# A change to a kernel

A Trainium2 kernel in raw Bass. Each change is traced through the code before it is run; then its result is given, and at the end why.

## The inputs

From the reference program:

~~~python
kernel_name = 'mk_adj_preln_d2_adj_r2_a67b18'
~~~

The reference program's inputs, by name, type and shape:

~~~text
x: float32 [4096, 128]
adj: float32 [4096, 4096]
L0_gnn_embed: float32 [128, 128]
L0_gnn_layer: float32 [256, 128]
L0_gnn_embed_bias: float32 [128]
L0_gnn_layer_bias: float32 [128]
L1_gnn_beta1: float32 [1]
L1_gnn_beta2: float32 [1]
~~~

## The kernel

This version passes the check below. Parts that the changes do not touch are left out, as marked.

~~~python
import numpy as np
import concourse.bass as bass
# ... lines 3 to 9 stand in the diff
    N, F = out.shape
    P = 128
    NB = N // P
    CH = 512
    CB = CH // P
    NC = N // CH
    TB = 4
    NT = NB // TB
    SB = 2
    NS = NB // SB
    ER = 2
    LAG = 4
    AW = 2 * F + 1
    XP = 4
    EPS, MAX_TANH, LN_EPS, NORM_EPS, LEAK = 1e-7, 1.0 - 1e-6, 1e-5, 1e-12, 0.3
# ... lines 25 to 29 left out
    PW = F + 1
    HB = 2
    HW = HB * CH
    AR = 6
    WR = 3
    MR = 2
# ... lines 36 to 42 stand in the diff
            return ctx.enter_context(nc.sbuf_tensor(name, shape, dt))
        def sem(name):
            return ctx.enter_context(nc.semaphore(name))
        ring_all = sb("ring", [P, AR * TB * CH + max((NT - AR) * TB * CH, NB * PW)])
        ring = ring_all[:, 0:NT * TB * CH].rearrange("p (k b i) -> p k b i", k=NT, b=TB)
        mirror_sums = ring_all[:, AR * TB * CH:AR * TB * CH + NB * PW].rearrange("p (b w) -> p b w", w=PW)
        x_sb = sb("x_sb", [P, NB, F])
# ... lines 50 to 52 left out
        set1 = sb("set1", [P, 2 * NB * F + NB])
        v_sb = set1[:, 0:NB * F].rearrange("p (b f) -> p b f", f=F)
        h1_sb = set1[:, NB * F:2 * NB * F].rearrange("p (b f) -> p b f", f=F)
        set1_h = set1[:, :].bitcast(f16)
        src0_all = sb("src0", [P, NB * AW], f16)
        src0 = src0_all[:, :].rearrange("p (b w) -> p b w", w=AW)
        xt0 = sb("xt0", [F, 2, N], f16)
        src = [src0, set1_h[:, 2 * N:2 * N + NB * AW].rearrange("p (b w) -> p b w", w=AW)]
        xt = [xt0, set1_h[:, 0:2 * N].rearrange("p (s n) -> p s n", s=2)]
        work = sb("work", [P, (ER + LAG) * SB * CH])
        e_ring = work[:, 0:ER * SB * CH].rearrange("p (r n) -> p r n", r=ER)
        m_ring = work[:, ER * SB * CH:(ER + LAG) * SB * CH].rearrange("p (r n) -> p r n", r=LAG)
        values = [work[:, i * HW:(i + 1) * HW] for i in range(VR)]
        words = [work[:, (VR + i) * HW:(VR + i + 1) * HW] for i in range(2)] + [h_all[:, 0:HW]]
        turned = [h_all[:, (1 + i) * HW:(2 + i) * HW] for i in range(MR)]
        def halves(w):
# ... lines 69 to 75 stand in the diff
        col_sums = sb("col_sums", [P, 2, AW])
        mean_row = sb("mean_row", [P, F])
        t1 = sb("t1", [P, CB, F])
        t2 = sb("t2", [P, CB, F])
        t3 = sb("t3", [P, CB, F])
# ... lines 81 to 88 stand in the diff
        lb = sb("lb", [P, F])
        bsq = sb("bsq", [P, F])
        y2 = sb("y2", [P, 2])
# ... lines 92 to 100 left out
        sums_all = col_sums[:, 0, 0:PW]
        sums_left = col_sums[:, 1, 0:PW]
        tiny = sb("tiny", [P, P], b16)
        fin = sb("fin", [P, 2, 4, CB])
# ... lines 105 to 111 stand in the diff
        hh = sb("hh", [P, NB])
        zero = sb("zero", [P, CB])
# ... lines 114 to 116 left out
        mean_var = sb("mean_var", [P, NB, 2])
        ext = sb("ext", [P, NB])
# ... lines 119 to 130 stand in the diff
        xt_before_ps = xt_ps
        columns_ps = s_ps[:, 0, ds((SB - 1) * CH, CH)]
        columns = [t[:, :, :].rearrange("p b f -> p (b f)") for t in (t1, t2)]
# ... lines 134 to 144 stand in the diff
        tile_in = [sem(f"tile_in{k}") for k in range(NT)]
        agg_tiles = sem("agg_tiles")
        vec = sem("vec")
        asked = sem("asked")
# ... lines 149 to 160 stand in the diff
        v_ready = sem("v_ready")
        bias_part = sem("bias_part")
# ... lines 163 to 200 left out
        flushed = sem("flushed")
# ... lines 202 to 204 left out
        total_made = sem("total_made")
        inverse_made = sem("inverse_made")
        averaged = sem("averaged")
        leaked = sem("leaked")
        squared = sem("squared")
        row_step = sem("row_step")
        scale_made = sem("scale_made")
        src_hi = sem("src_hi")
        out_ready = sem("out_ready")
        stored = sem("stored")
        adj_tiles = adj_t.rearrange("t c p (b i) -> t c p b i", b=TB)
        x_v = x.rearrange("p (b f) -> p b f", f=F)
        out_v = out.rearrange("(b p) f -> p b f", p=P)
        adj_v = adj.rearrange("(b p) j -> b p j", p=P)
        def wait(eng, s, value):
            if not isinstance(value, int) or value > 0:
                eng.wait_ge(s, value)
# ... lines 222 to 230 left out
        half, rows_of, tile_of = [], [], []
# ... lines 232 to 243 left out
                        half.append(Half(la, a, b, h, len(half), off, off // 2 if b > a else None, la * NC + a,
                                         own_tile, own_tile + 1))
# ... lines 246 to 251 stand in the diff
        columns_before = {n: sum(m < n for m in turned_at) for n in turned_at}
        SUMS_AT = 2 * NC - 1
# ... lines 254 to 256 left out
        def at(n):
            return half[n] if 0 <= n < NH else None
        def blocks(r):
            return range(r * CB, (r + 1) * CB)
        def c_last(c):
            return isinstance(c, int) and c == NC - 1
        PAUSES = 12
        ASKS_CHUNK = 5
        ASKS_ROWS = (3, 1)
# ... lines 266 to 273 stand in the diff
            for k in range(NT):
                load(k, 0)
            with sp.Fori(1, NC) as c:
                for k in range(NT):
                    sp.wait_ge(agg_tiles, (c - 1) * NT + (k + 1))
                    load(k, c)
            def pair_tiles():
                for q, (k, c, _, _) in enumerate(tile_of):
                    if q < AR:
                        sp.wait_ge(agg_tiles, (NC - 1) * NT + (q + 1))
                    else:
                        _, _, own, mir = tile_of[q - AR]
                        if mir is None:
                            sp.wait_ge(own_made, own + 1)
                        else:
                            sp.wait_ge(mir_made, mir + 1)
                    sp.dma_start(ring[:, q % AR, :, :], adj_tiles[k, c, :, :, :])\
                        .then_inc(tile_in[q % AR], 16)
            def all_tiles():
                for la in range(2):
                    for k in range(NT):
                        if la == 0:
                            sp.wait_ge(agg_tiles, (NC - 1) * NT + (k + 1))
                        else:
                            sp.wait_ge(mask_done[0], (NC - 1) * NS + 2 * k + 2)
                        load(k, 0)
                    with sp.Fori(1, NC) as c:
                        for k in range(NT):
                            sp.wait_ge(mask_done[la], (c - 1) * NS + (2 * k + 2))
                            load(k, c)
            sp.wait_ge(flags, 1)
            with sp.If(sp.value_load(beta_big[0:1, 0:1]) == 0):
# ... lines 306 to 311 stand in the diff
            pool.memset(ones[:, :], 1.0).then_inc(consts_made, 1)
            pool.memset(ones_h[:, :], 1.0).then_inc(consts_made, 1)
            pool.memset(p_log[:, :], P_LOG).then_inc(consts_made, 1)
            pool.memset(tiny[:, :], TINY_SUM).then_inc(consts_made, 1)
            pool.wait_ge(consts_made, 5)
            pool.affine_select(out=ident[:, :], in_=ident[:, :], compare_op=ALU.not_equal, fill=1.0,
                               base=0, pattern=[[-1, P]], channel_multiplier=1).then_inc(consts_made, 1)
            pool.wait_ge(consts_made, 6)
            pool.memset(tiny[ds(QP, QP), :], 0.0).then_inc(consts_made, 1)
            pool.wait_ge(consts_made, 7)
            pool.wait_ge(h1_done, NC)
            pool.memset(src[0][:, :, 2 * F:AW], FS).then_inc(consts_made, 1)
            pool.wait_ge(xn_ready[0], NC)
            pool.wait_ge(agg_tiles, NC * NT)
            pool.memset(src[1][:, :, 2 * F:AW], FS).then_inc(consts_made, 1)
            pool.wait_ge(flags, 1)
            with pool.If(pool.value_load(beta_big[0:1, 0:1]) != 0):
                for la in range(2):
# ... lines 330 to 334 left out
                    pool.dma_start(adj_rows, adj_v[0, :, :]).then_inc(rows_in[la], 16)
                    with pool.Fori(1, NB) as b:
# ... lines 337 to 377 stand in the diff
                for b in range(CB):
                    nc.tensor.transpose(rows_ps[:, b, :], at_sb[:, ts(b, P)], ident[:, :])
                for b in range(CB):
                    last = nc.tensor.matmul(w_ps[:, b, :], at_sb[:, ts(b, P)], w2[:, :], start=True, stop=True)
# ... lines 382 to 386 left out
            def aggregate(c, parity, prev, prev2):
                agg = acc_ps[:, parity, :]
                for k in range(NT):
# ... lines 390 to 399 left out
                    if prev and k == 0:
                        pe.wait_ge(at_ready, c)
                        wait(pe, w_read, c - 1)
                        layer_product(w_ps, rows_ps)
# ... lines 404 to 409 stand in the diff
            aggregate(1, 1, True, False)
            with pe.Fori(1, NC // 2) as c2:
# ... lines 412 to 428 left out
            def scores(la, c, t):
                wait(pe, clamped[la], c * NS + (t - 1))
# ... lines 431 to 440 left out
            def weighted_sum(la, c, t):
                pe.wait_ge(pl_done[la], c * NS + (t + 1))
                if t == 0:
                    wait(pe, acc_out[la], c)
# ... lines 445 to 455 left out
            def row_maxima(la):
                def block_row(b):
                    for j in range(NC):
                        wait(pe, sm_read[la], b * NC + j)
# ... lines 460 to 491 left out
            def shifted_attention(la):
# ... lines 493 to 507 left out
                if la == 0:
                    pe.wait_ge(consts_made, 9)
# ... lines 510 to 519 left out
            def pair_scores(x):
                wait(pe, raised, x.n)
# ... lines 522 to 532 left out
            def turns(back):
                pe.wait_ge(lo_made, back.n + 1)
                wait(pe, mir_made, back.off)
# ... lines 536 to 539 left out
            def mirrored_sum(x):
                pe.wait_ge(mir_made, x.off + 1)
                wait(pe, flushed, x.pair)
# ... lines 543 to 545 left out
                for u in range(HB):
                    for ib in range(CB):
# ... lines 548 to 551 left out
                        nc.tensor.matmul(mir_ps[:, x.h, ds(u * PW, F)], w[:, WORD_HI, col], src[x.la][:, q, 0:F],
                                         start=False, stop=False)
# ... lines 554 to 566 stand in the diff
                for u in range(HB):
                    for ib in range(CB):
                        col, q = ds(u * CH + ib * P, P), x.b * CB + x.h * HB + u
                        opens = x.n == r.first and u == 0 and ib % 2 == 0
# ... lines 571 to 623 left out
            pe.wait_ge(consts_made, 8)
            with pe.If(pe.value_load(beta_big[0:1, 0:1]) == 0):
                pairs()
            with pe.Else():
                for la in range(2):
                    pe.wait_ge(consts_made, 8 + la)
                    shifted_attention(la)
        @block.scalar
        def _(act):
# ... lines 633 to 639 stand in the diff
                act.dma_start(dst, s).then_inc(weights_in, 16)
            asks = [0, 0]
            def on(func, dst, s, **kw):
                asks[1] += 1
                act.wait_ge(asked, asks[0] + asks[1])
                nc.scalar.activation(dst, s, func, **kw).then_inc(told, 1)
            def log_terms(z, plus, minus):
                on(ACT.Ln, plus, z, bias=1.0)
                on(ACT.Ln, minus, z, bias=1.0, scale=-1.0)
            def sm(i, w):
                return small[:, i, 0:w]
            def g_out(r):
# ... lines 652 to 680 stand in the diff
                nc.scalar.activation(xt[la][:, 0, ds(c * CH, CH)], ps, ACT.Copy).then_inc(xt_hi[la], 1)
            def row_lengths(c, rows_ps):
                act.wait_ge(w_done, c + 1)
                for b in range(CB):
                    last = nc.scalar.activation(unused[:, b, :], rows_ps[:, b, :], ACT.Square,
                                                accum_out=lengths[:, b:b + 1])
                last.then_inc(lengths_made, 1)
            def gnn_chunk(c, parity, first):
                act.wait_ge(agg_tiles, c * NT + NT)
                if first:
                    act.wait_ge(h1_copied, NC)
                else:
                    act.wait_ge(w_done, c)
                nc.scalar.activation(at_sb, acc_ps[:, parity, :], ACT.Copy).then_inc(at_ready, 1)
# ... lines 695 to 706 left out
            def chunk_squares():
                asked_for()
                for b in range(CB):
                    last = nc.scalar.activation(t3[:, b, :], t1[:, b, :], ACT.Square,
                                                accum_out=small[:, 2, CB + b:CB + b + 1])
                last.then_inc(told, 1)
            def chunk_relu(c):
# ... lines 714 to 718 left out
                for b in range(CB):
                    last = nc.scalar.activation(t3[:, b, :], t2[:, b, :], ACT.Square,
                                                accum_out=small[:, 2, CB + b:CB + b + 1])
# ... lines 722 to 844 left out
            def raise_scores(x):
                act.wait_ge(scored, x.n + 1)
                wait(act, own_added, x.n + 1 - VR)
                nc.scalar.activation(values[x.n % VR], score_ps, ACT.Exp, bias=beta_bias[:, x.la:x.la + 1],
                                     scale=beta_scale[:, x.la:x.la + 1]).then_inc(raised, 1)
# ... lines 850 to 863 left out
            def first_total(i):
                act.wait_ge(row_summed, i + 1)
                wait(act, inverse_made, i)
                nc.scalar.activation(sums_in.rearrange("p (k b) w -> p k (b w)", k=2), own_ps, ACT.Copy)\
                    .then_inc(total_made, 1)
            def row_averages(i):
                act.wait_ge(inverse_made, i + 1)
                for b in range(CB):
                    last = nc.scalar.activation(rows_x[i % 2][:, b, :], sums_in[:, b, 0:F], ACT.Copy,
                                                scale=fin[:, i % 2, 0, b:b + 1])
                last.then_inc(averaged, 1)
            def row_squares(i):
                act.wait_ge(leaked, i + 1)
                wait(act, xt_done[1], i - 1)
                for b in range(CB):
                    last = nc.scalar.activation(rows_n[i % 2][:, b, :], rows_x[i % 2][:, b, :], ACT.Square,
                                                accum_out=fin[:, i % 2, 1, b:b + 1])
# ... lines 881 to 883 left out
            def row_normalised(i):
                act.wait_ge(scale_made, i + 1)
                for b in range(CB):
                    last = nc.scalar.activation(rows_n[i % 2][:, b, :], rows_x[i % 2][:, b, :], ACT.Copy,
                                                scale=fin[:, i % 2, 2, b:b + 1])
                last.then_inc(xn_ready[1], 1)
            def columns_leave(n):
                la, c = turned_at[n]
                act.wait_ge(xt_done[la], c + 1)
                if la:
                    wait(act, xt_lo[1], c)
                nc.scalar.activation(columns[la], columns_ps, ACT.Copy).then_inc(columns_out, 1)
            def columns_high(n):
                la, c = turned_at[n]
                act.wait_ge(columns_out, columns_before[n] + 1)
                nc.scalar.activation(xt[la][:, 0, ds(c * CH, CH)], columns[la], ACT.Copy).then_inc(xt_hi[la], 1)
            def slot(n):
                if n % LAYER == SUMS_AT + 1:
# ... lines 902 to 905 left out
                    nc.scalar.activation(sums_all, sums_all_ps, ACT.Copy).then_inc(sums_copied, 1)
                    act.wait_ge(sums_copied, la + 1)
                    nc.scalar.activation(sums_parts, sums_all, ACT.Copy).then_inc(sums_split, 1)
# ... lines 909 to 912 left out
                first = x and x.off is not None and x.h == 1 and x.a == 0
# ... lines 914 to 917 left out
                if at(n):
                    raise_scores(at(n))
                if i is not None and first:
# ... lines 921 to 927 stand in the diff
                    row_squares(i)
                i = row_ending.get(n - 9)
                if i is not None and i < NC:
# ... lines 931 to 945 left out
        def _(dve):
# ... lines 947 to 956 left out
            def sm(i, w):
                return small[:, i, 0:w]
            def total(dst, s):
                step(V.tensor_reduce(dst, s, axis=AX.X, op=ALU.add))
            def inv_sqrt(y, v, t):
                step(V.tensor_scalar(y.bitcast(i32), v.bitcast(i32), 1, None, ALU.logical_shift_right))
                step(V.tensor_scalar(y.bitcast(i32), y.bitcast(i32), -1.0, float(0x5F3759DF), ALU.mult, ALU.add))
                for _ in range(3):
                    step(V.tensor_tensor(t, y, y, ALU.mult))
                    step(V.scalar_tensor_tensor(t, t, -0.5, v, ALU.mult, ALU.mult))
                    step(V.scalar_tensor_tensor(y, t, 1.5, y, ALU.add, ALU.mult))
# ... lines 968 to 991 left out
            def product_scalars(nw, c, gb, ww, y, w, meanwhile=None):
                z, th, den, al, xy, x2 = (sm(i, w) for i in (4, 5, 6, 11, 12, 13))
                step(V.tensor_tensor(z, nw, c, ALU.mult))
                ask(V.tensor_scalar(z, z, EPS, None, ALU.max))
                step(V.reciprocal(al, z))
                step(V.tensor_tensor(al, al, c, ALU.mult))
                if meanwhile:
                    meanwhile()
                answered()
                step(V.tensor_tensor(al, al, th, ALU.mult))
                V.tensor_tensor(xy, al, gb, ALU.mult)
                step(V.tensor_tensor(x2, al, al, ALU.mult))
                V.tensor_scalar(xy, xy, 2.0, 1.0, ALU.mult, ALU.add)
                step(V.tensor_tensor(x2, x2, ww, ALU.mult))
                step(V.scalar_tensor_tensor(den, x2, y, xy, ALU.mult, ALU.add))
                step(V.tensor_scalar(den, den, EPS, None, ALU.max))
                V.scalar_tensor_tensor(xy, xy, y, al, ALU.add, ALU.mult)
                step(V.reciprocal(den, den))
# ... lines 1010 to 1015 stand in the diff
                    ins = V.bn_stats(stats[:, b, :], x_sb[:, b, :])
                step(ins)
# ... lines 1018 to 1053 stand in the diff
            step(V.tensor_tensor(cross, cross, x2, ALU.mult))
            step(V.tensor_tensor(rr, rr, cross, ALU.add))
            norm(sm(0, NB), sm(1, NB), rr, EPS, NB)
# ... lines 1057 to 1059 left out
            V.tensor_scalar(scr_b[:, 0, :], eb[:, :], small[:, 13, 0:1], None, ALU.mult).then_inc(bias_part, 1)
            for b in range(NB):
                if b + 1 < NB:
# ... lines 1063 to 1069 stand in the diff
            step(V.tensor_scalar(beta_scale[:, :], beta[:, :], 1.0 / FS ** 2, None, ALU.mult))
            step(V.tensor_scalar(beta_bias[:, :], beta_abs[:, :], -1.0, P_LOG, ALU.mult, ALU.add))
            step(V.tensor_scalar(beta_sign[:, :], beta[:, :], 0.0, None, ALU.is_ge))
            step(V.tensor_scalar(beta_sign[:, :], beta_sign[:, :], 2.0, -1.0, ALU.mult, ALU.add))
# ... lines 1074 to 1083 left out
            def gnn_chunk(c, first):
                w_in = w_last_ps if c_last(c) else w_ps
                rows = ds(c * CB, CB)
                both, squares = slice(CB, 2 * CB), small[:, 2, 0:2 * CB]
# ... lines 1088 to 1100 left out
                for b in range(CB):
                    ins = V.scalar_tensor_tensor(t2[:, b, :], t1[:, b, :], 1.0, t1[:, b, :], ALU.mult, ALU.mult,
                                                 accum_out=small[:, 2, CB + b:CB + b + 1])
                step(ins)
                V.tensor_tensor(sm(7, CB), sm(7, CB), lengths, ALU.mult)
                for b in range(CB):
                    ins = V.scalar_tensor_tensor(t2[:, b, :], t1[:, b, :], 1.0, lb[:, :], ALU.mult, ALU.mult,
                                                 accum_out=small[:, 9, b:b + 1])
                step(ins)
                V.tensor_copy(sm(10, CB), small[:, 2, both]).then_inc(w_read, 1)
# ... lines 1111 to 1136 left out
                for b in range(CB):
                    ins = V.scalar_tensor_tensor(t3[:, b, :], t2[:, b, :], 0.0, t2[:, b, :], ALU.max, ALU.mult,
                                                 accum_out=small[:, 2, CB + b:CB + b + 1])
# ... lines 1140 to 1156 left out
            both, squares = slice(CB, 2 * CB), small[:, 2, 0:2 * CB]
# ... lines 1158 to 1374 left out
            def row_maxima(la):
                dve.wait_ge(xt_lo[la], NC)
                with dve.Fori(0, NB) as b:
                    dve.wait_ge(rows_in[la], b * 16 + 16)
                    for j in range(NC):
# ... lines 1380 to 1383 left out
                        V.scalar_tensor_tensor(t2[:, :, :].rearrange("p b f -> p (b f)"), s_ps[:, 0, 0:CH],
                                               beta_sign[:, la:la + 1], t1[:, :, :].rearrange("p b f -> p (b f)"),
                                               ALU.mult, ALU.add).then_inc(max_step[la], 1)
# ... lines 1387 to 1390 left out
                    V.tensor_reduce(ext[:, ds(b, 1)], ext8[:, :], axis=AX.X, op=ALU.max).then_inc(rows_used[la], 1)
# ... lines 1392 to 1395 left out
                V.tensor_copy(neg_t[:, :], s_ps[0:NB, 1, 0:P]).then_inc(neg_ready[la], 1)
# ... lines 1397 to 1421 left out
            def own_mask(x):
                dve.wait_ge(lo_made, x.n + 1)
                if x.h == 0:
                    tile_wait(dve, x.own_tile)
                V.scalar_tensor_tensor(values[x.n % VR], ring[:, x.own_tile % AR, ds(x.h * HB, HB), :]
                                       .rearrange("p b i -> p (b i)"), 0.0, words[x.n % WR],
                                       ALU.is_gt, ALU.mult).then_inc(own_made, 1)
            def mirrored_mask(x):
                dve.wait_ge(mir_turned, x.off + 1)
                wait(dve, mir_added, x.off + 1 - MR)
# ... lines 1432 to 1436 left out
            def flush(x):
                dve.wait_ge(mir_added, x.off + 1)
                wait(dve, flushed, x.pair)
                kept = mirror_sums[:, ds(x.b * CB, CB), :].rearrange("p (k b) w -> p k (b w)", k=2)
                V.tensor_tensor(kept, kept, mir_ps, ALU.add).then_inc(flushed, 1)
            def row_total(i):
                r = rows_of[i]
                both = sums_in.rearrange("p (k b) w -> p k (b w)", k=2)
# ... lines 1445 to 1454 stand in the diff
                V.scalar_tensor_tensor(t, t, LEAK, t, ALU.mult, ALU.max).then_inc(leaked, 1)
                if r.la == 1:
                    dve.wait_ge(leaked, i + 1)
                    q = ds(r.a * CB, CB)
                    V.tensor_tensor(x_sb[:, q, :], x_sb[:, q, :], t, ALU.add).then_inc(out_ready, 1)
# ... lines 1460 to 1501 left out
            def slot(n):
# ... lines 1503 to 1513 left out
                if i is not None and rows_of[i].a == 0:
                    row_total(i)
                if x:
                    own_mask(x)
                if n - 1 in turned_at:
# ... lines 1519 to 1525 stand in the diff
                    row_scale(i, 0)
                i = row_ending.get(n - 8)
                if i is not None and i < NC:
                    row_scale(i, 1)
                    low_rows(i)
            def between(i):
# ... lines 1532 to 1539 stand in the diff
            with dve.Else():
                for la in range(2):
                    shifted_attention(la)
def kernel(x, adj, L0_gnn_embed, L0_gnn_layer, L0_gnn_embed_bias, L0_gnn_layer_bias, L1_gnn_beta1, L1_gnn_beta2):
    import concourse.bacc as bacc
# ... lines 1545 to 1551 stand in the diff
    arrays = {f"in_{k}": np.ascontiguousarray(a) for k, a in arrays.items()}
    nc = bacc.Bacc("TRN2", target_bir_lowering=False, num_devices=1)
    args = [nc.dram_tensor(k, a.shape, mybir.dt.float32, kind="ExternalInput").ap() for k, a in arrays.items()]
# ... lines 1555 to 1557 left out
~~~

## The check

Each version is built for the chip and then run in the instruction-level simulator with its race detector on. The run must end, and the outputs must be finite and agree with the reference within bounds. A version can fail by a data race, a semaphore race, a deadlock, NaN or inf, wrong values, a read of memory that it has not written, or a refusal by the build. The simulator fills memory that was never written with NaN and refuses most reads of bytes that still belong to an earlier tile.

## Change 1, to the kernel above

~~~diff
--- before.py
+++ after.py
@@ -3,7 +3,7 @@
 import concourse.mybir as mybir
 from collections import namedtuple
 from contextlib import ExitStack
-def build(nc, x, adj, adj_t, embed, layer, embed_bias, layer_bias, beta1, beta2, out):
+def build(nc, x, x_t, adj, adj_t, embed, layer, embed_bias, layer_bias, beta1, beta2, out):
     f32, f16, b16, i32 = mybir.dt.float32, mybir.dt.float16, mybir.dt.bfloat16, mybir.dt.int32
     ACT, ALU, AX = mybir.ActivationFunctionType, mybir.AluOpType, mybir.AxisListType
     ts, ds = bass.ts, bass.ds
@@ -36,7 +36,8 @@
     VR = 4
     TINY_SUM = 2.0 ** -105
     QP = 32
-    WARM = 10
+    WARM = 30
+    EARLY_WARM = 4
     ctx = ExitStack()
     with ctx:
         def sb(name, shape, dt=f32):
@@ -69,7 +70,10 @@
             return w.bitcast(f16).rearrange("p (n s) -> p s n", s=2)
         WORD_LO, WORD_HI = 0, 1
         adj_rows = work[:, 0:N]
-        scr_a = work[:, 0:NB * F].rearrange("p (b f) -> p b f", f=F)
+        scr_a = work[:, 0:NB * PW].rearrange("p (b w) -> p b w", w=PW)
+        gb_sb = scr_a[:, :, F]
+        sq_sb = set1[:, 0:N]
+        xt_in_sb = xt0[:, :, :].rearrange("p s n -> p (s n)").bitcast(f32)
         scr_b = xt0[:, :, :].rearrange("p s n -> p (s n)").bitcast(f32)[:, 0:NB * F].rearrange("p (b f) -> p b f", f=F)
         accs = sb("accs", [P, CB, 2 * F])
         sums_in = accs[:, :, :].rearrange("p b w -> p (b w)")[:, 0:CB * PW].rearrange("p (b w) -> p b w", w=PW)
@@ -81,8 +85,10 @@
         rows_x, rows_n = ([t, h_all[:, (1 + MR) * HW + j * CB * F:(1 + MR) * HW + (j + 1) * CB * F]
                            .rearrange("p (b f) -> p b f", f=F)] for j, t in ((0, t1[:, :, :]), (1, t3[:, :, :])))
         at_sb = accs[:, :, :].rearrange("p b w -> p (b w)")[:, 0:CH]
+        centre = at_sb[:, 0:P]
         unused = accs[:, :, :].rearrange("p b w -> p (b w)")[:, CH:2 * CH].rearrange("p (b f) -> p b f", f=F)
-        w1 = sb("w1", [F, 2 * F])
+        w1 = sb("w1", [F, 2 * F + 1])
+        web = w1[:, F:F + 1]
         w2 = sb("w2", [F, F])
         sums_parts = w1[:, 0:F].bitcast(b16)[:, 0:PW]
         eb = sb("eb", [P, F])
@@ -105,7 +111,6 @@
         ident = sb("ident", [P, P])
         ones = sb("ones", [P, P])
         ht_sb = src0_all[:, 0:2 * N].bitcast(f32)
-        web = sb("web", [F, 1])
         ones_h = sb("ones_h", [P, P], f16)
         small = sb("small", [P, 16, NB])
         lengths = small[:, 11, NB // 2:NB // 2 + CB]
@@ -119,12 +124,12 @@
         ext8 = sb("ext8", [P, NC])
         s_ps = ctx.enter_context(nc.psum_tensor("s_ps", [P, 2, SB * CH], f32))
         acc_ps = ctx.enter_context(nc.psum_tensor("acc_ps", [P, CB, 512], f32))
-        g_ps = [s_ps[:, i, 0:CH].rearrange("p (b f) -> p b f", f=F) for i in range(2)]
+        g_ps = [s_ps[:, i, :].rearrange("p (k n) -> p k n", k=2)[:, :, 0:2 * PW] for i in range(2)]
         h1_ps = [s_ps[:, i // 2, ts(i % 2, CH)].rearrange("p (b f) -> p b f", f=F) for i in range(4)]
-        gb_ps = acc_ps[:, 0, 0:NB]
+        hh_ps = acc_ps[:, 0, 0:NB]
         w_ps = s_ps[:, 0, 0:CH].rearrange("p (b f) -> p b f", f=F)
         xt_ps = s_ps[:, 1, 0:CH]
-        ht_ps = [acc_ps[:, 2 + i, :] for i in range(2)]
+        ht_ps = [acc_ps[:, 1 + i, :] for i in range(3)]
         rows_ps = s_ps[:, 0, CH:2 * CH].rearrange("p (b f) -> p b f", f=F)
         rows_last_ps = acc_ps[:, 2, :].rearrange("p (b f) -> p b f", f=F)
         w_last_ps = acc_ps[:, 3, :].rearrange("p (b f) -> p b f", f=F)
@@ -134,11 +139,13 @@
         score_ps = s_ps[:, 0, :]
         turn_ps = s_ps[:, 1, :].rearrange("p (b j) -> p b j", b=CB)
         own_ps = acc_ps[:, 0:2, 0:2 * PW]
+        last_own_ps = g_ps[1]
         mir_ps = acc_ps[:, 2:4, 0:2 * PW]
         sums_all_ps = acc_ps[:, 0, 2 * PW:3 * PW]
         slot_ps = s_ps[:, 0, 0:CH]
         early_ps = acc_ps[:, 1, 0:AW]
         x_in = [sem(f"x_in{i}") for i in range(XP)]
+        xt_in = [sem(f"xt_in{i}") for i in range(XP)]
         embed_in = sem("embed_in")
         weights_in = sem("weights_in")
         consts_made = sem("consts_made")
@@ -149,12 +156,15 @@
         told = sem("told")
         flags = sem("flags")
         mean_made = sem("mean_made")
-        xs_ready = sem("xs_ready")
+        centre_made = sem("centre_made")
+        deviations_made = sem("deviations_made")
+        closing = sem("closing")
         web_made = sem("web_made")
         ht_done = sem("ht_done")
         ht_copied = sem("ht_copied")
         g_done = sem("g_done")
-        gb_done = sem("gb_done")
+        ht_squared = sem("ht_squared")
+        hh_done = sem("hh_done")
         h1_done = sem("h1_done")
         g_copied = sem("g_copied")
         h1_copied = sem("h1_copied")
@@ -246,6 +256,7 @@
         NH = len(half)
         LAYER = NH // 2
         NP = NC * (NC - 1) // 2
+        LAST_ROW = len(rows_of) - 1
         row_ending = {r.last: i for i, r in enumerate(rows_of)}
         LAST_CHUNK_AT = 12
         turned_at = {LAST_CHUNK_AT: (0, NC - 1), **{rows_of[a].last + (11 if a == 5 else 10): (1, a) for a in range(NC)}}
@@ -266,8 +277,15 @@
         block = ctx.enter_context(nc.Block())
         @block.sync
         def _(sp):
+            def x_columns(i):
+                sp.dma_start(xt_in_sb[:, ts(i, N // XP)], x_t[:, ts(i, N // XP)]).then_inc(xt_in[i], 16)
+            def x_rows(i):
+                sp.dma_start(x_sb[:, ts(i, NB // XP), :], x_v[:, ts(i, NB // XP), :]).then_inc(x_in[i], 16)
+            x_columns(0)
             for i in range(XP):
-                sp.dma_start(x_sb[:, ts(i, NB // XP), :], x_v[:, ts(i, NB // XP), :]).then_inc(x_in[i], 16)
+                if i + 1 < XP:
+                    x_columns(i + 1)
+                x_rows(i)
             sp.wait_ge(x_in[XP - 1], 16)
             def load(k, c):
                 sp.dma_start(ring[:, k, :, :], adj_tiles[k, c, :, :, :]).then_inc(tile_in[k], 16)
@@ -306,6 +324,8 @@
                 pair_tiles()
             with sp.Else():
                 all_tiles()
+            sp.wait_ge(out_ready, NC)
+            sp.dma_start(out_v[:, ds((NC - 1) * CB, CB), :], x_sb[:, ds((NC - 1) * CB, CB), :]).then_inc(stored, 16)
         @block.gpsimd
         def _(pool):
             pool.memset(ident[:, :], 0.0).then_inc(consts_made, 1)
@@ -337,41 +357,51 @@
                         pool.wait_ge(rows_used[la], b)
                         pool.dma_start(adj_rows, adj_v[ds(b, 1), :, :].rearrange("o p j -> p (o j)"))\
                             .then_inc(rows_in[la], 16)
-            with pool.Fori(0, NC) as c:
+            with pool.Fori(0, NC - 1) as c:
                 pool.wait_ge(out_ready, c + 1)
                 pool.dma_start(out_v[:, ds(c * CB, CB), :], x_sb[:, ds(c * CB, CB), :]).then_inc(stored, 16)
             pool.wait_ge(stored, 16 * NC)
         @block.tensor
         def _(pe):
             pe.wait_ge(consts_made, 6)
-            pe.wait_ge(embed_in, 16 * 2)
-            def h_transposes(r):
-                pe.wait_ge(xs_ready, r + 1)
-                wait(pe, ht_copied, r - 1)
-                for b in range(CB):
-                    last = nc.tensor.transpose(ht_ps[r % 2][:, ts(b, P)], scr_b[:, r * CB + b, :], ident[:, :])
-                last.then_inc(ht_done, 1)
-            h_transposes(0)
+            for _ in range(EARLY_WARM):
+                nc.tensor.matmul(acc_ps[:, 3, 0:P], ident[:, :], ident[:, :], start=True, stop=True)
+            pe.wait_ge(centre_made, 1)
+            def h_columns(r):
+                if r % 2 == 0:
+                    pe.wait_ge(xt_in[r // 2], 16)
+                wait(pe, ht_copied, r - 2)
+                nc.tensor.matmul(ht_ps[r % 3], centre, xt_in_sb[:, ts(r, CH)], start=True, stop=True)\
+                    .then_inc(ht_done, 1)
+            def h_lengths(r):
+                pe.wait_ge(ht_squared, r + 1)
+                for b in blocks(r):
+                    last = nc.tensor.matmul(hh_ps[:, b:b + 1], sq_sb[:, ts(b, P)], ones[:, 0:1], start=True, stop=True)
+                last.then_inc(hh_done, 1)
+            def products(r):
+                wait(pe, g_copied, r - 1)
+                for b in range(CB):
+                    last = nc.tensor.matmul(g_ps[r % 2][:, b // 2, ts(b % 2, PW)], ht_sb[:, ts(r * CB + b, P)],
+                                            w1[:, 0:PW], start=True, stop=True)
+                last.then_inc(g_done, 1)
+            h_columns(0)
+            h_columns(1)
             for r in range(NC):
-                if r + 1 < NC:
-                    h_transposes(r + 1)
-                pe.wait_ge(ht_copied, r + 1)
-                wait(pe, g_copied, r - 1)
-                for b in range(CB):
-                    last = nc.tensor.matmul(g_ps[r % 2][:, b, :], ht_sb[:, ts(r * CB + b, P)], w1[:, 0:F],
-                                            start=True, stop=True)
-                last.then_inc(g_done, 1)
-                if r == 0:
+                if r + 2 < NC:
+                    h_columns(r + 2)
+                h_lengths(r)
+                if r == 1:
                     pe.wait_ge(web_made, 1)
-                for b in blocks(r):
-                    last = nc.tensor.matmul(gb_ps[:, b:b + 1], ht_sb[:, ts(b, P)], web[:, :], start=True, stop=True)
-                last.then_inc(gb_done, 1)
+                if r % 2:
+                    products(r // 2)
+            for r in range(NC // 2, NC):
+                products(r)
             pe.wait_ge(weights_in, 16 * 5)
             pe.wait_ge(g_copied, NC)
             for r in range(NC):
                 wait(pe, h1_copied, r - 3)
                 for b in range(CB):
-                    last = nc.tensor.matmul(h1_ps[r % 4][:, b, :], ht_sb[:, ts(r * CB + b, P)], w1[:, F:2 * F],
+                    last = nc.tensor.matmul(h1_ps[r % 4][:, b, :], ht_sb[:, ts(r * CB + b, P)], w1[:, ds(PW, F)],
                                             start=True, stop=True)
                 last.then_inc(h1_done, 1)
             def layer_product(w_ps, rows_ps):
@@ -404,6 +434,7 @@
                     if prev2 and k == 3:
                         pe.wait_ge(xn_ready[0], c - 1)
                         transposes(0, xt_ps)
+            pe.wait_ge(closing, 1)
             for _ in range(WARM):
                 nc.tensor.matmul(acc_ps[:, 1, 0:P], ident[:, :], ht_sb[:, 0:P], start=True, stop=True)
             aggregate(0, 0, False, False)
@@ -554,13 +585,16 @@
                         last = nc.tensor.matmul(mir_ps[:, x.h, o], w[:, WORD_LO, col], src[x.la][:, q, F:AW],
                                                 start=False, stop=ib == CB - 1)
                 last.then_inc(mir_added, 1)
+            def own_of(i):
+                return last_own_ps if i == LAST_ROW else own_ps
             def own_sum(x):
                 r = rows_of[x.row]
                 pe.wait_ge(own_made, x.n + 1)
                 if x.n == LAYER:
                     pe.wait_ge(consts_made, 9)
-                if x.n == r.first:
+                if x.n == r.first and x.row != LAST_ROW:
                     wait(pe, total_made, x.row)
+                own_ps = own_of(x.row)
                 if x.n % LAYER == SUMS_AT - 2:
                     pe.wait_ge(sums_copied, x.la + 1)
                 w = halves(values[x.n % VR])
@@ -633,7 +667,7 @@
             act.dma_start(w1[:, 0:F], embed).then_inc(embed_in, 16)
             act.dma_start(eb[:, :], embed_bias.rearrange("(a f) -> a f", a=1).to_broadcast([P, F]))\
                 .then_inc(embed_in, 16)
-            for dst, s in ((w1[:, F:2 * F], layer[0:F, :]), (w2[:, :], layer[F:2 * F, :]),
+            for dst, s in ((w1[:, ds(PW, F)], layer[0:F, :]), (w2[:, :], layer[F:2 * F, :]),
                            (lb[:, :], layer_bias.rearrange("(a f) -> a f", a=1).to_broadcast([P, F])),
                            (beta[:, 0:1], beta1.rearrange("(a f) -> a f", a=1).to_broadcast([P, 1])),
                            (beta[:, 1:2], beta2.rearrange("(a f) -> a f", a=1).to_broadcast([P, 1]))):
@@ -652,29 +686,46 @@
                 act.wait_ge(g_done, r + 1)
                 for b in range(CB):
                     q = r * CB + b
-                    nc.scalar.activation(h1_sb[:, q, :], g_ps[r % 2][:, b, :], ACT.Square,
+                    nc.scalar.activation(h1_sb[:, q, :], g_ps[r % 2][:, b // 2, ds(b % 2 * PW, F)], ACT.Square,
                                          accum_out=small[:, 10, q:q + 1])
-                nc.scalar.activation(scr_a[:, ts(r, CB), :], g_ps[r % 2], ACT.Copy).then_inc(g_copied, 1)
+                nc.scalar.activation(scr_a[:, ts(r, CB), :].rearrange("p (k b) w -> p k (b w)", k=2), g_ps[r % 2],
+                                     ACT.Copy).then_inc(g_copied, 1)
             def h1_out(r):
                 act.wait_ge(h1_done, r + 1)
                 if r == 0:
                     act.wait_ge(g_copied, NC)
-                nc.scalar.activation(h1_sb[:, ts(r, CB), :], h1_ps[r % 4], ACT.Copy).then_inc(h1_copied, 1)
+                    act.wait_ge(deviations_made, 1)
+                for b in range(CB):
+                    q = r * CB + b
+                    last = nc.scalar.activation(h1_sb[:, q, :], h1_ps[r % 4][:, b, :], ACT.Copy, scale=ext[:, q:q + 1])
+                last.then_inc(h1_copied, 1)
             act.wait_ge(consts_made, 2)
             nc.scalar.activation(unused[:, 0, 0:1], ones[:, 0:1], ACT.Ln)
+            def h_out(r):
+                act.wait_ge(ht_done, r + 1)
+                nc.scalar.activation(ht_sb[:, ds(r * CH, CH)], ht_ps[r % 3], ACT.Relu).then_inc(ht_copied, 1)
+            def h_squares(r):
+                act.wait_ge(ht_copied, r + 1)
+                nc.scalar.activation(sq_sb[:, ds(r * CH, CH)], ht_sb[:, ds(r * CH, CH)], ACT.Square)\
+                    .then_inc(ht_squared, 1)
+            h_out(0)
             for r in range(NC):
-                act.wait_ge(ht_done, r + 1)
-                nc.scalar.activation(ht_sb[:, ds(r * CH, CH)], ht_ps[r % 2], ACT.Relu).then_inc(ht_copied, 1)
-                if r:
-                    g_out(r - 1)
+                if r + 1 < NC:
+                    h_out(r + 1)
+                h_squares(r)
+                if r % 2:
+                    g_out(r // 2)
+            for r in range(NC // 2, NC - 1):
+                g_out(r)
             log_terms(sm(4, NB), sm(5, NB), sm(6, NB))
             g_out(NC - 1)
+            for r in range(0, 3):
+                h1_out(r)
             on(ACT.Tanh, sm(5, NB), sm(4, NB))
-            for r in range(NC // 2):
+            for r in range(3, NC - 1):
                 h1_out(r)
             log_terms(sm(4, NB), sm(5, NB), sm(6, NB))
-            for r in range(NC // 2, NC):
-                h1_out(r)
+            h1_out(NC - 1)
             start = asks[1]
             def split_columns(la, c, ps):
                 act.wait_ge(xt_done[la], c + 1)
@@ -921,7 +972,7 @@
                     first_flush(x)
                 if at(n):
                     high_halves(at(n))
-                if i is not None:
+                if i is not None and i != LAST_ROW:
                     row_averages(i)
                 i = row_ending.get(n - 6)
                 if i is not None and i < NC:
@@ -1010,6 +1061,8 @@
                 V.tensor_scalar(x2, x2, -1.0, 1.0, ALU.mult, ALU.add)
                 step(V.tensor_tensor(xy, xy, den, ALU.mult))
                 step(V.tensor_tensor(x2, x2, den, ALU.mult))
+            dve.wait_ge(consts_made, 6)
+            V.tensor_scalar(centre, ident[:, :], -1.0 / F, None, ALU.add).then_inc(centre_made, 1)
             for i in range(XP):
                 dve.wait_ge(x_in[i], 16)
                 for b in range(i * NB // XP, (i + 1) * NB // XP):
@@ -1018,36 +1071,32 @@
                 V.memset(sm(0, NB), 0.0)
                 for b in range(i * NB // XP, (i + 1) * NB // XP):
                     ins = V.bn_aggr(mean_var[:, b, :], stats[:, b, :])
-            dve.wait_ge(embed_in, 16 * 2)
-            V.scalar_tensor_tensor(bsq[:, :], w1[:, 0:F], 1.0, eb[:, :], ALU.mult, ALU.mult,
-                                   accum_out=web[:, :]).then_inc(web_made, 1)
+                if i == 0:
+                    dve.wait_ge(embed_in, 16 * 2)
+                    V.scalar_tensor_tensor(bsq[:, :], w1[:, 0:F], 1.0, eb[:, :], ALU.mult, ALU.mult,
+                                           accum_out=web).then_inc(web_made, 1)
             step(ins)
-            step(V.tensor_scalar(sm(0, NB), mean_var[:, :, 1], LN_EPS, None, ALU.add))
-            inv_sqrt(sm(1, NB), sm(0, NB), sm(2, NB))
-            for r in range(NC):
-                for b in blocks(r):
-                    ins = V.tensor_scalar(scr_b[:, b, :], x_sb[:, b, :], mean_var[:, b, 0:1], small[:, 1, b:b + 1],
-                                          ALU.subtract, ALU.mult)
-                ins.then_inc(xs_ready, 1)
-            dve.wait_ge(xs_ready, NC)
             dve.wait_ge(weights_in, 16 * 5)
             for i, b in enumerate((eb, lb)):
                 dve.wait_ge(web_made, i + 1)
                 V.scalar_tensor_tensor(bsq[:, :], b[:, :], 1.0, b[:, :], ALU.mult, ALU.mult,
                                        accum_out=y2[:, i:i + 1]).then_inc(web_made, 1)
-            for b in range(NB):
-                ins = V.scalar_tensor_tensor(v_sb[:, b, :], scr_b[:, b, :], 0.0, scr_b[:, b, :],
-                                             ALU.max, ALU.mult, accum_out=hh[:, b:b + 1])
-            step(ins)
+            step(V.tensor_scalar(sm(0, NB), mean_var[:, :, 1], LN_EPS, None, ALU.add))
+            inv_sqrt(ext[:, :], sm(0, NB), sm(2, NB))
+            step(V.tensor_tensor(sm(3, NB), ext[:, :], ext[:, :], ALU.mult))
+            dve.wait_ge(hh_done, NC)
+            ins = V.tensor_tensor(hh[:, :], hh_ps, sm(3, NB), ALU.mult)
+            ins.then_inc(deviations_made, 1)
+            dve.wait_ge(deviations_made, 1)
             norm(sm(0, NB), sm(1, NB), hh[:, :], EPS, NB)
             atanh_over(sm(2, NB), sm(0, NB), sm(1, NB), NB)
+            step(V.tensor_tensor(sm(2, NB), sm(2, NB), ext[:, :], ALU.mult))
             dve.wait_ge(g_copied, NC)
             norm(sm(0, NB), sm(1, NB), sm(10, NB), EPS, NB)
-            dve.wait_ge(gb_done, NC)
-            product_scalars(sm(0, NB), sm(2, NB), gb_ps, sm(10, NB), y2[:, 0:1], NB)
+            product_scalars(sm(0, NB), sm(2, NB), gb_sb, sm(10, NB), y2[:, 0:1], NB)
             xy, x2, rr, cross = (sm(i, NB) for i in (12, 13, 3, 9))
-            V.tensor_tensor(rr, xy, xy, ALU.mult)
-            V.tensor_tensor(cross, xy, gb_ps, ALU.mult)
+            V.tensor_tensor(rr, xy, xy, ALU.mult).then_inc(closing, 1)
+            V.tensor_tensor(cross, xy, gb_sb, ALU.mult)
             step(V.tensor_scalar(sm(7, NB), x2, y2[:, 0:1], None, ALU.mult))
             V.tensor_tensor(rr, rr, sm(10, NB), ALU.mult)
             step(V.scalar_tensor_tensor(cross, cross, 2.0, sm(7, NB), ALU.mult, ALU.add))
@@ -1063,7 +1112,7 @@
                     V.tensor_scalar(scr_b[:, b + 1, :], eb[:, :], small[:, 13, b + 1:b + 2], None, ALU.mult)\
                         .then_inc(bias_part, 1)
                 dve.wait_ge(bias_part, b + 1)
-                V.scalar_tensor_tensor(v_sb[:, b, :], scr_a[:, b, :], small[:, 12, b:b + 1],
+                V.scalar_tensor_tensor(v_sb[:, b, :], scr_a[:, b, 0:F], small[:, 12, b:b + 1],
                                        scr_b[:, b, :], ALU.mult, ALU.add).then_inc(v_ready, 1)
             step(V.tensor_scalar(beta_nsign[:, :], beta[:, :], -1.0, None, ALU.mult))
             step(V.tensor_tensor(beta_abs[:, :], beta[:, :], beta_nsign[:, :], ALU.max))
@@ -1445,10 +1494,20 @@
                 if r.a:
                     dve.wait_ge(row_summed, i + 1)
                     dve.wait_ge(flushed, half[r.first].la * NP + r.a * NC - r.a * (r.a + 1) // 2)
-                    V.tensor_tensor(both, own_ps, mirror_sums[:, ds(r.a * CB, CB), :]
+                    V.tensor_tensor(both, last_own_ps if i == LAST_ROW else own_ps, mirror_sums[:, ds(r.a * CB, CB), :]
                                     .rearrange("p (k b) w -> p k (b w)", k=2), ALU.add).then_inc(total_made, 1)
                 dve.wait_ge(total_made, i + 1)
                 V.reciprocal(fin[:, i % 2, 0, :], sums_in[:, :, F]).then_inc(inverse_made, 1)
+            def last_row():
+                t, q = rows_x[LAST_ROW % 2], (NC - 1) * CB
+                sums = sums_in[:, :, 0:F]
+                V.scalar_tensor_tensor(t, sums, LEAK, sums, ALU.mult, ALU.max).then_inc(leaked, 1)
+                dve.wait_ge(leaked, LAST_ROW + 1)
+                dve.wait_ge(inverse_made, LAST_ROW + 1)
+                for b in range(CB):
+                    last = V.scalar_tensor_tensor(x_sb[:, q + b, :], t[:, b, :], fin[:, LAST_ROW % 2, 0, b:b + 1],
+                                                  x_sb[:, q + b, :], ALU.mult, ALU.add)
+                last.then_inc(out_ready, 1)
             def row_leaky(i):
                 t, r = rows_x[i % 2], rows_of[i]
                 dve.wait_ge(averaged, i + 1)
@@ -1519,7 +1578,7 @@
                     columns_low(n - 1)
                 if n % LAYER == SUMS_AT + 1:
                     sums_in_parts(n // LAYER)
-                if n - 5 in row_ending:
+                if n - 5 in row_ending and n < NH:
                     row_leaky(row_ending[n - 5])
                 i = row_ending.get(n - 7)
                 if i is not None and i < NC:
@@ -1532,8 +1591,14 @@
                 slot(i + 1)
             def pairs():
                 last_chunk(between)
-                for n in range(PAUSES + 1, NH + 5):
+                for n in range(PAUSES + 1, NH + 1):
                     slot(n)
+                own_mask(at(NH - 1))
+                row_total(LAST_ROW - 1)
+                flush(at(NH - 3))
+                row_total(LAST_ROW)
+                row_leaky(LAST_ROW - 1)
+                last_row()
             dve.wait_ge(flags, 1)
             with dve.If(dve.value_load(beta_big[0:1, 0:1]) == 0):
                 pairs()
@@ -1545,7 +1610,7 @@
     from concourse.bass_utils import run_bass_kernel_spmd
     x, adj = np.asarray(x), np.asarray(adj)
     tiles = adj.T.reshape(8, 4, 128, 8, 512).transpose(0, 3, 2, 1, 4).reshape(8, 8, 128, 2048)
-    arrays = {"x": x.reshape(32, 128, 128).transpose(1, 0, 2).reshape(128, 4096), "adj": adj, "adj_t": tiles,
+    arrays = {"x": x.reshape(32, 128, 128).transpose(1, 0, 2).reshape(128, 4096), "x_t": x.T, "adj": adj, "adj_t": tiles,
               "embed": L0_gnn_embed, "layer": L0_gnn_layer,
               "embed_bias": L0_gnn_embed_bias, "layer_bias": L0_gnn_layer_bias,
               "beta1": L1_gnn_beta1, "beta2": L1_gnn_beta2}
~~~

### Trace

1. The hunks in order.
- Signature and host: `x_t` is added to `build` and to `arrays`, in matching position (`x`, `x_t`, `adj`, ...).
- Constants: `WARM = 30`, `EARLY_WARM = 4`.
- SBUF views: `scr_a` grows to NB*PW in `work`; `gb_sb` is its column F; `sq_sb` is `set1[:, 0:N]`; `xt_in_sb` is `xt0` as f32; `centre` is `at_sb[:, 0:P]`; `w1` is one column wider and holds `web`.
- PSUM: `g_ps` covers two banks per slot, `hh_ps` is acc bank 0, `ht_ps` is acc banks 1 to 3, `last_own_ps = g_ps[1]`.
- Semaphores: `xt_in`, `centre_made`, `deviations_made`, `closing`, `ht_squared`, `hh_done` added; `xs_ready`, `gb_done` removed.
- SP: loads interleave `x_columns` and `x_rows`, and SP stores the last output chunk. Pool stores NC-1 chunks.
- PE: `h_columns`, `h_lengths` and `products` replace transposes; `own_of` selects the bank of the last row.
- ACT: `h_out`, `h_squares`, scaled `h1_out`; no `row_averages` for the last row.
- DVE: centring matrix, unscaled hidden rows, `last_row`, and a hand-written tail in `pairs`.

2. Sizes and views. N=4096, F=128, NB=32, CH=512, NC=8, PW=129. `scr_a` needs 32*129=4128 of `work`'s 6144 floats. `xt0` holds 2*4096 f16, which is 4096 f32, so `xt_in_sb` fits. `g_ps` uses 258 of 512 floats per bank, and each matmul output of 129 columns stays in one bank. All fit.

3. Is `centre` made from finished data? DVE waits `consts_made >= 6`, which is the count after `affine_select`. PE waits `centre_made` before `h_columns(0)`. `centre` is symmetric, so `centre.T @ x_t` is x minus its mean. `unused` starts at float 512 of `accs`, so ACT's dummy Ln does not touch it. This closes.

4. PE and ACT opening loop, by hand. PE issues columns 0 and 1, then at r=0 column 2 with `ht_copied >= 0`, then lengths 0 on `ht_squared >= 1`. ACT runs `h_out(0)`, `h_out(1)`, `h_squares(0)`. At r=1 PE issues column 3 (`ht_copied >= 1`), lengths 1, and `products(0)`; ACT runs `h_out(2)`, `h_squares(1)`, `g_out(0)`. At r=7 there is no new column; lengths 7 and `products(3)` need `g_copied >= 2`, supplied at ACT's r=5. Products 4 to 7 then pair with `g_out(4..7)`. The bank of `ht_ps[r % 3]` was last used at r-3, and `ht_copied >= r-2` covers that read. No cycle appears.

5. Does the opening of DVE fit? `hh` is read after `hh_done >= 8`, so all writes to acc bank 0 have landed. `ext` is stepped before `deviations_made`, and `h1_out(0)` waits for it. ReLU commutes with the positive factor `ext`; `hh` is multiplied by its square, and `sm(2)` and `h1` by it once. The end of `atanh_over` is left out, so whether its last result is stepped cannot be checked.

6. Reuse of bytes. DVE writes `scr_b` and `v_sb` only after `hh_done >= NC`. The skill page on TensorE has matmuls completing in program order, so reads of `xt_in_sb` and `sq_sb` are over by then. `WARM` reads `ht_sb[:, 0:P]`, f16 columns 0 to 255; Pool's memset of `src[0]` starts at column 256. `closing` is incremented after `hh_ps` was read, so `aggregate(0, 0, ...)` may take bank 0.

7. ACT's request order is log terms, `g_out(7)`, three `h1_out`, Tanh, four `h1_out`, log terms, `h1_out(7)`. PE issues every h1 product before it waits for `closing`, so Tanh is reached, DVE is answered and `closing` rises. No deadlock.

8. Output counts. `out_ready` must reach 8: rows 8 to 14 give 7, `last_row` gives the eighth. Pool takes seven stores, SP the last, and `stored` reaches 16*8.

9. `last_own_ps` shares banks with `turn_ps`. By the flush formula, rows ascend; the last row has halves NH-2 and NH-1, and the last mirrored half is NH-3. Whether `own_made` for NH-2 follows the mirrored mask of NH-3 depends on left-out lines of `slot`. This stays open.

10. The new DVE tail is `own_mask(at(NH - 1))`, `row_total(LAST_ROW - 1)`, `flush(at(NH - 3))`, `row_total(LAST_ROW)`, `row_leaky(LAST_ROW - 1)`, `last_row()`. LAST_ROW is 15. `row_total(14)` writes `sums_in` and then `inverse_made` reaches 15.

11. Who reads `sums_in` of row 14? ACT's `row_averages(14)` still runs, as only LAST_ROW is skipped. It waits `inverse_made >= 15`, then reads `sums_in[:, b, 0:F]` four times, and only then increments `averaged` to 15.

12. What holds `row_total(15)` back from overwriting the same single buffer? Its lines are `dve.wait_ge(row_summed, i + 1)` = 16, `dve.wait_ge(flushed, ...)` = 28+56-28 = 56, then the add into `both`, which is `sums_in`. Neither is raised to its count by ACT: the 56th `flushed` is DVE's own, from `flush(at(NH - 3))`, and `row_summed` follows PE's `own_sum(NH-1)`.

13. Could PE depend on ACT's averages indirectly? `own_sum(15)` waits `own_made >= NH`, which DVE issued before `row_total(14)`. The `total_made` wait is dropped for the last row. `mir_added` for NH-3 rests on `mir_made` and `flushed`. None of these needs `averaged >= 15`.

14. Does DVE wait for `averaged` elsewhere before the overwrite? `row_leaky(14)` contains `dve.wait_ge(averaged, i + 1)`, which would order the two, but it now stands after `row_total(15)`. In the old loop `row_leaky(14)` ran at n = NH+2, since NH+2-5 = NH-3 is the row's end; the last row ends two halves later, and its total came later too. The hand-written order moves the needed wait behind the write. The architecture page states that engines run in parallel and order only through semaphores.

15. So DVE's write of `sums_in` for row 15 and ACT's read for row 14 are unordered. `fin` does not collide, since rows 14 and 15 use different parities; the sums do. Timing might keep the values right, but the race detector sees no edge.

16. Weighing: the opening rewrite closes wherever its lines are printed. The bank sharing of step 9 and the end of `atanh_over` remain unseen. The certain finding is the unordered overwrite of `sums_in` in the tail, present on every schedule of the `pairs` path. The forecast is a data race.

Verdict before the run: it fails with a data race (chance of passing: 7 in 100).

### Result

The version failed with a data race.

~~~text
RaceCondition: Single-core race (core 0)
WRITE(accs) without proper synchronization with prior op READ(accs) which is Activation instruction #664, but this WRITE is only synchronized with Activation instructions through #663.
Prior Instruction I-14282 : ACT Activation wait:S[inverse_made]>=15 out=[dt.float32@t1_set:[[512, 128], [1, 128]]] in=[dt.float32@accs_set:[[1024, 128], [1, 128]], 0, dt.float32@fin_set:[[32, 128], [1, 1]], 0] func=ActivationFunctionType.Copy 
Current Instruction I-17697 : DVE TensorTensor wait:S[flushed]>=56 out=[dt.float32@accs_set:[[1024, 128], [1, 516]]] in=[dt.float32@s_ps_set+1024:[[2048, 128], [512, 2], [1, 258]], dt.float32@ring_set+15900:[[16416, 128], [1, 516]]] op=AluOpType.add  update:S[total_made]++1
~~~

## Trying a fix

Steps 14 and 15 found it. The `accs` bytes are `sums_in`: the READ is ACT's `row_averages(14)`, waiting for `inverse_made` 15, and the WRITE is DVE's row 15 add, waiting for `flushed` 56. `row_leaky(14)` already waits for `averaged` 15, so it goes first.

~~~diff
--- before.py
+++ after.py
@@ -1597,6 +1597,6 @@
                 row_total(LAST_ROW - 1)
                 flush(at(NH - 3))
+                row_leaky(LAST_ROW - 1)
                 row_total(LAST_ROW)
-                row_leaky(LAST_ROW - 1)
                 last_row()
             dve.wait_ge(flags, 1)
~~~

`averaged` reaches 15 only after the four reads, and DVE now waits for it before the add. ACT's averages need `inverse_made` 15, raised by `row_total(14)` earlier, so no cycle appears on printed lines. `leaked` still goes 15, 16 and `out_ready` 7, 8. The remaining risk is a later fault in `last_row` or the final stores, hidden by this stop; the shared banks of `last_own_ps` had apparently been written without complaint. Chance of passing: 87 in 100.

The patched version stopped with an error in the simulator.

~~~text
RuntimeError: Attempt to update semaphore #212 stored but it's being used by a software dma
~~~

### A second try, on top of the first

The first fault is gone: the run got past the `accs` race, and a second one that it hid now shows. The message says that `stored` is in use by a software DMA when another kind of update reaches it. Pool's seven stores, `pool.Fori(0, NC - 1)`, are descriptors generated in software and each adds 16 to `stored`. The change moved the eighth store to SP, a hardware-generated DMA, and left `.then_inc(stored, 16)` on it. Step 8 added up to 16 * 8 but did not ask who increments. The repair has to give SP's store its own semaphore and keep every store awaited: Pool then waits for 16 * 7, SP for 16. Moving the store back to Pool would undo that part of the change. The other printed DMA semaphores each have one kind of issuer.

~~~diff
--- before.py
+++ after.py
@@ -223,4 +223,5 @@
         out_ready = sem("out_ready")
         stored = sem("stored")
+        last_stored = sem("last_stored")
         adj_tiles = adj_t.rearrange("t c p (b i) -> t c p b i", b=TB)
         x_v = x.rearrange("p (b f) -> p b f", f=F)
@@ -326,5 +327,7 @@
                 all_tiles()
             sp.wait_ge(out_ready, NC)
-            sp.dma_start(out_v[:, ds((NC - 1) * CB, CB), :], x_sb[:, ds((NC - 1) * CB, CB), :]).then_inc(stored, 16)
+            sp.dma_start(out_v[:, ds((NC - 1) * CB, CB), :], x_sb[:, ds((NC - 1) * CB, CB), :])\
+                .then_inc(last_stored, 16)
+            sp.wait_ge(last_stored, 16)
         @block.gpsimd
         def _(pool):
@@ -361,5 +364,5 @@
                 pool.wait_ge(out_ready, c + 1)
                 pool.dma_start(out_v[:, ds(c * CB, CB), :], x_sb[:, ds(c * CB, CB), :]).then_inc(stored, 16)
-            pool.wait_ge(stored, 16 * NC)
+            pool.wait_ge(stored, 16 * (NC - 1))
         @block.tensor
         def _(pe):
~~~

Only Pool now increments `stored`, seven times for 112, and only SP increments `last_stored`, once for 16, so both final waits can be met. One more semaphore is needed; the message numbers `stored` 212 of 256, which likely leaves room. The SP store starts after `out_ready` 8, which DVE raises last. What remains is wrong values, since the stop came at the stores, or a refusal in lines left out. Chance of passing: 88 in 100.

The patched version passed the check.

The run confirms both patches together; the patched version was not run on a chip. Moving `row_leaky` forward cures the race by using the `averaged` wait already there, and gives up the overlap of row 15's add with row 14's averages. `last_stored` cures the refusal and leaves the last store on SP. The first try alone ended in that refusal, so its output values were never compared. The printed lines show no further place to mend.

## Why change 1 failed

The rule comes from the architecture page of the Trainium skill: engines run in parallel and order only through semaphores. A single buffer may be rewritten only behind its last reader on another engine. What ordered the pair in the passing kernel is partly left out: the lines of `slot` that placed these two totals are not printed, and `row_leaky` held the same `averaged` wait. A chip is exposed too, since ACT could average row 15's sums; whether timing would hide it is not run.

The second fault has its own rule, shown by the simulator's message: a semaphore in use by a software DMA takes no update of another kind. The Trainium skill's page on DMA, which says to dedicate a semaphore to DMA, agrees in spirit. Before the change Pool issued all eight stores, so the semaphore had one kind of issuer. What a chip does with the mixed one is not run.

The trace in hindsight. Steps 11 to 14 decided the race: the `averaged` wait stands after the overwrite, and no other wait covers ACT's read. The recounted 28+56-28 = 56 holds.

Step 4 is false in "supplied at ACT's r=5": `g_out(1)` runs at r=3 and brings `g_copied` to 2. The no-cycle conclusion stands.

Step 8 is false in "`stored` reaches 16*8": the sum is right, but seven software DMAs and one from SP shared the semaphore, and the simulator refused that. The forecast of a data race was right, with this second fault behind it.

Step 14's "its total came later too" rested on left-out `slot` lines. Step 5 left the end of `atanh_over` open and step 9 the sharing of `last_own_ps` with `turn_ps`. The patched version changes neither and passes, so the check finds no fault there in the simulator. The chip is not run.

To carry over. When a software-pipelined tail is unrolled by hand, check for each single buffer that the wait on its last reader on another engine still stands before the next write, not after it. When a DMA moves to another engine, check also who else increments its semaphore, not only the total.
